# GNN layer kernel in raw Bass: gating the residual-row loads behind the edge loop, plus reworked pass count, gather issue and partial-sum transpose

A Trainium2 kernel in raw Bass, reviewed for correctness before it was run.

## The reference

~~~python
import numpy as np
import jax
import jax.numpy as jnp
def _softmax(x, axis=-1):
    return jax.nn.softmax(x, axis=axis)
def _gelu(x):
    return jax.nn.gelu(x, approximate=True)
def _silu(x):
    return jax.nn.silu(x)
def _sigmoid(x):
    return jax.nn.sigmoid(x)
def _layernorm(x, axis=-1, eps=1e-05):
    m = jnp.mean(x, axis=axis, keepdims=True)
    v = jnp.var(x, axis=axis, keepdims=True)
    return (x - m) / jnp.sqrt(v + eps)
def _scatter_add(tgt, idx, src, axis=0):
    return tgt.at[idx].add(src)
def _segment_sum(src, seg, n):
    return jax.ops.segment_sum(src, seg, n)
kernel_name = 'mk_gnn_preln_d1_gnn_r8_6d8190'
def setup_inputs(seed: int=0):
    np.random.seed(seed)
    _w = jnp.asarray
    def _rec_inputs():
        import jax
        import jax.numpy as jnp
        _gk = jax.random.key(seed)
        x = -0.0006008 + 1.001 * jax.random.normal(jax.random.fold_in(_gk, 1), (6250, 256), jnp.float32)
        _s = jax.random.randint(jax.random.fold_in(_gk, 2), (50000,), 0, 6250, jnp.int32)
        _d = jax.random.randint(jax.random.fold_in(_gk, 3), (50000,), 0, 6250, jnp.int32)
        _loop = jnp.arange(6250, dtype=jnp.int32)
        src = jnp.concatenate([_s, _d, _loop])
        dst = jnp.concatenate([_d, _s, _loop])
        _o = jnp.argsort(dst, stable=True)
        src = src[_o]
        dst = dst[_o]
        edge_attr_256 = -0.000128692 + 0.999872 * jax.random.normal(jax.random.fold_in(_gk, 12), (106250, 256), jnp.float32)
        return (x, src, dst, edge_attr_256)
    x, src, dst, edge_attr_256 = _rec_inputs()
    def _L0_gnn_setup():
        import jax, jax.numpy as jnp
        import numpy as np
        N_NODES = 1250
        N_EDGES = 20000
        D_IN = 256
        D_EDGE = 256
        D_HID = 256
        D_OUT = 256
        key = jax.random.key(seed)
        ks = jax.random.split(key, 12)
        s = 1.0 / np.sqrt(D_IN)
        se = 1.0 / np.sqrt(D_EDGE)
        sh = 1.0 / np.sqrt(D_HID)
        return {'nfeat': jax.random.normal(ks[0], (N_NODES, D_IN), dtype=jnp.float32), 'efeat': jax.random.normal(ks[1], (N_EDGES, D_EDGE), dtype=jnp.float32), 'src': jax.random.randint(ks[2], (N_EDGES,), 0, N_NODES, dtype=jnp.int32), 'dst': jax.random.randint(ks[3], (N_EDGES,), 0, N_NODES, dtype=jnp.int32), 'Wq': jax.random.uniform(ks[4], (D_IN, D_HID), jnp.float32, -s, s), 'bq': jax.random.uniform(ks[5], (D_HID,), jnp.float32, -s, s), 'Wk': jax.random.uniform(ks[6], (D_IN, D_HID), jnp.float32, -s, s), 'bk': jax.random.uniform(ks[7], (D_HID,), jnp.float32, -s, s), 'We': jax.random.uniform(ks[8], (D_EDGE, D_HID), jnp.float32, -se, se), 'be': jax.random.uniform(ks[9], (D_HID,), jnp.float32, -se, se), 'Wr': jax.random.uniform(ks[10], (D_HID, D_OUT), jnp.float32, -sh, sh), 'br': jax.random.uniform(ks[11], (D_OUT,), jnp.float32, -sh, sh)}
    _L0_gnn_all = _L0_gnn_setup()
    _L0_gnn_in = {k: v for k, v in _L0_gnn_all.items() if k in ('Wq', 'bq', 'Wk', 'bk', 'We', 'be', 'Wr', 'br')}
    del _L0_gnn_all
    return {'x': x, 'src': src, 'dst': dst, 'edge_attr_256': edge_attr_256, 'L0_gnn_Wq': _L0_gnn_in['Wq'], 'L0_gnn_bq': _L0_gnn_in['bq'], 'L0_gnn_Wk': _L0_gnn_in['Wk'], 'L0_gnn_bk': _L0_gnn_in['bk'], 'L0_gnn_We': _L0_gnn_in['We'], 'L0_gnn_be': _L0_gnn_in['be'], 'L0_gnn_Wr': _L0_gnn_in['Wr'], 'L0_gnn_br': _L0_gnn_in['br']}
def reference(x, src, dst, edge_attr_256, L0_gnn_Wq, L0_gnn_bq, L0_gnn_Wk, L0_gnn_bk, L0_gnn_We, L0_gnn_be, L0_gnn_Wr, L0_gnn_br):
    import jax
    import jax.numpy as jnp
    def _L0_gnn_ref(nfeat, efeat, src, dst, Wq, bq, Wk, bk, We, be, Wr, br):
        import jax, jax.numpy as jnp
        import numpy as np
        N_NODES = 1250
        N_EDGES = 20000
        D_IN = 256
        D_EDGE = 256
        D_HID = 256
        D_OUT = 256
        n_nodes = nfeat.shape[0]
        eq = nfeat @ Wq + bq
        ek = nfeat @ Wk + bk
        e = efeat @ We + be
        m = jax.nn.relu(eq[dst] + ek[src] + e)
        ft = jax.ops.segment_sum(m, dst, num_segments=n_nodes)
        return ft @ Wr + br
    h = jnp.maximum(_layernorm(x, axis=-1), 0.0)
    x = x + _L0_gnn_ref(h, edge_attr_256, src, dst, L0_gnn_Wq, L0_gnn_bq, L0_gnn_Wk, L0_gnn_bk, L0_gnn_We, L0_gnn_be, L0_gnn_Wr, L0_gnn_br)
    return x
_drawn_inputs = setup_inputs
def setup_inputs(seed=0):
    import zlib
    import numpy as np
    out = dict(_drawn_inputs(seed))
    spreads = {}
    factors = {'L0_gnn_br': 6.673}
    for name, (base, spread) in spreads.items():
        noise = np.random.default_rng([zlib.crc32(name.encode()), seed]).standard_normal(out[name].shape)
        drawn = base * np.exp(spread * noise) if base else spread * noise
        out[name] = jnp.asarray(drawn.astype(out[name].dtype))
    for name, factor in factors.items():
        out[name] = (out[name] * factor).astype(out[name].dtype)
    return out
~~~

## The kernel before

This version failed with a data race:

~~~text
RaceCondition: Single-core race (core 0)
WRITE(k_rows) without proper synchronization with prior op READ(k_rows) which is DVE instruction #1406, but this WRITE is only synchronized with DVE instructions through #1398. The current op is SDMA packets on HWDGE queue of SP (qSPDynamicHW) engines 0,1,2,3,4,5,6,7,8,9,10,11,12,13,14,15 (#1002 on engine 0).
Prior Instruction I-1568 : DVE TensorTensor wait:S[m_lo_ready]>=R[DVE_tmp_1459] out=[dt.float32@pre_set+1024:[[2048, 128], [1, 1024]]] in=[dt.float32@p_edge_set+1024:[[2048, 128], [1, 1024]], dt.float32@k_rows_set+3072:[[4096, 128], [1, 1024]]] op=AluOpType.add  update:S[pre_ready]++1
Current Instruction I-400 :  SP DMACopy out=[dt.float32@k_rows_set+3072:[[4096, 128], [1, 256]]] in=[dt.float32@in_x_set:[[256, 128], [1, 256]]] queue=qSPDynamicHW mode=Copy oob_is_err=True cce_op=AluOpType.bypass single_packet=False ant_dge_precooked=True  update:S[xo_loaded_0]+=16
~~~

~~~python
import numpy as np
import concourse.bass as bass
from concourse import mybir
from contextlib import ExitStack
LANES = 128
NODES = 6250
EDGES = 106250
D = 256
HALVES = D // LANES
BLOCKS = 50
ROWS = BLOCKS * LANES
TILES = 4
GROUP = TILES * LANES
GROUPS = -(-EDGES // GROUP)
UNROLL = 4
BODIES = GROUPS // UNROLL
CHUNKS = 2
GPART = GROUPS // CHUNKS
WIN = 48
PASSES = -(-NODES // WIN)
NO_NODE = -1
FAR = 1 << 20
EPS = 1e-5
XPARTS = 5
XPART = BLOCKS // XPARTS
NRING = 2
assert GROUPS % UNROLL == 0 and GROUPS % CHUNKS == 0 and PASSES * WIN <= ROWS
def gnn_program(nc, x, dst_groups, dst_lanes, src_lanes, edges, Wq, bq, Wk, bk, We, be, Wr, br, out):
    F32, F32R = mybir.dt.float32, mybir.dt.float32r
    I32, I16 = mybir.dt.int32, mybir.dt.int16
    ALU, ACT, AX = mybir.AluOpType, mybir.ActivationFunctionType, mybir.AxisListType
    k_table = nc.dram_tensor("k_table", (ROWS, D), F32, kind="Internal").ap()
    q_table = nc.dram_tensor("q_table", (2, ROWS, D), F32R, kind="Internal").ap()
    rel_table = nc.dram_tensor("rel_table", (GROUPS, GROUP), I16, kind="Internal").ap()
    range_table = nc.dram_tensor("range_table", (2, GROUPS), F32, kind="Internal").ap()
    x_blocks = x.rearrange("(b p) d -> b p d", p=LANES)
    out_blocks = out.rearrange("(b p) d -> b p d", p=LANES)
    k_blocks = k_table.rearrange("(b p) d -> b p d", p=LANES)
    q_blocks = q_table.rearrange("s (b p) d -> s b p d", p=LANES)
    ctx = ExitStack()
    with ctx:
        def sb(name, shape, dt):
            return ctx.enter_context(nc.sbuf_tensor(name, shape, dt))
        def pb(name, shape):
            return ctx.enter_context(nc.psum_tensor(name, shape, F32))
        def sem(name):
            return ctx.enter_context(nc.semaphore(name))
        ident = sb("ident", [LANES, LANES], F32)
        window_cols = sb("window_cols", [LANES, PASSES * WIN], I16)
        lane_raw = sb("lane_raw", [2 * WIN, PASSES], F32)
        lane_wrap = sb("lane_wrap", [2 * WIN, 1], F32)
        lane_node = sb("lane_node", [2 * WIN, PASSES], F32)
        lane_id = sb("lane_id", [2 * WIN, 1], F32)
        src_idx = sb("src_idx", [LANES, GROUPS, TILES], I32)
        dst_idx = sb("dst_idx", [LANES, GROUPS, TILES], I32)
        rel_idx = sb("rel_idx", [LANES, GROUPS, TILES], F32)
        rel_g = sb("rel_g", [GPART, CHUNKS, GROUP], I16)
        top_g = sb("top_g", [GPART, CHUNKS], F32)
        low_g = sb("low_g", [GPART, CHUNKS], F32)
        win_g = sb("win_g", [GPART, CHUNKS], F32)
        ranges = sb("ranges", [LANES, 2, GROUPS], F32)
        spans = sb("spans", [LANES, GROUPS], F32)
        span = sb("span", [LANES, 1], F32)
        narrow = sb("narrow", [LANES, 1], F32)
        win_f = sb("win_f", [LANES, GROUPS], F32)
        win_tab = sb("win_tab", [LANES, GROUPS], I32)
        n_pass = sb("n_pass", [LANES, 1], I32)
        w_hi = sb("w_hi", [LANES, HALVES, 2 * D], F32R)
        w_lo = sb("w_lo", [LANES, HALVES, 2 * D], F32R)
        we_hi = sb("we_hi", [LANES, HALVES, D], F32R)
        we_lo = sb("we_lo", [LANES, HALVES, D], F32R)
        wr_hi = sb("wr_hi", [LANES, HALVES, D], F32R)
        wr_lo = sb("wr_lo", [LANES, HALVES, D], F32R)
        bias = sb("bias", [LANES, 2 * D], F32)
        bias_e = sb("bias_e", [LANES, D], F32)
        bias_r = sb("bias_r", [LANES, D], F32)
        stats = sb("stats", [LANES, BLOCKS, 6], F32)
        norm = sb("norm", [LANES, 6, BLOCKS], F32)
        mean2, diff, var, root, rstd, shift = (norm[:, i, :] for i in range(6))
        hn = sb("hn", [LANES, NRING, D], F32)
        hT_hi = sb("hT_hi", [LANES, NRING, D], F32R)
        hT_lo = sb("hT_lo", [LANES, NRING, D], F32R)
        kq = sb("kq", [LANES, NRING, 2 * D], F32)
        q_hi = sb("q_hi", [LANES, NRING, D], F32R)
        q_lo = sb("q_lo", [LANES, NRING, D], F32R)
        ft = sb("ft", [LANES, HALVES, ROWS], F32)
        edge = sb("edge", [LANES, 4, HALVES, GROUP], F32)
        edge_hi = sb("edge_hi", [LANES, 2, HALVES, GROUP], F32R)
        edge_lo = sb("edge_lo", [LANES, 2, HALVES, GROUP], F32R)
        k_rows = sb("k_rows", [LANES, 4, TILES, D], F32)
        idx = sb("idx", [LANES, 4, TILES], I32)
        q_win = sb("q_win", [2 * WIN, 4, D], F32R)
        rel_row = sb("rel_row", [2 * WIN, 4, GROUP], I16)
        pick = sb("pick", [2 * WIN, 2, GROUP], F32R)
        send = sb("send", [LANES, 2, TILES, LANES], F32R)
        pre = sb("pre", [LANES, 2, TILES * D], F32)
        m_hi = sb("m_hi", [LANES, 2, TILES * D], F32R)
        m_lo = sb("m_lo", [LANES, 2, TILES * D], F32R)
        x_all = ft[:].rearrange("p h r -> p (h r)").rearrange("p (b d) -> p b d", d=D)
        xo = k_rows[:, 3, 0:NRING]
        dst_g = pre[0:GPART, 0, :].bitcast(I32).rearrange("p (c e) -> p c e", c=CHUNKS)
        dst_f = pre[0:GPART, 1, :].rearrange("p (c e) -> p c e", c=CHUNKS)
        w_raw = k_rows[:, 0].rearrange("p t d -> p (t d)").rearrange("p (h n) -> p h n", h=HALVES)
        we_raw = k_rows[:, 1, 0:HALVES]
        wr_raw = k_rows[:, 2, 0:HALVES]
        part = sb("part", [WIN, 2, D], F32)
        p_edge = pb("p_edge", [LANES, 2, TILES * D])
        p_sum = pb("p_sum", [LANES, 2, 512])
        p_turn = pb("p_turn", [LANES, 2, 512])
        s_dst = sem("dst_loaded")
        s_lanes = sem("lanes_loaded")
        s_wload = sem("weights_loaded")
        s_range = sem("range_stored")
        s_ranges = sem("ranges_loaded")
        s_rel = sem("rel_stored")
        s_prep = sem("prep_step")
        s_tab = sem("window_table_ready")
        s_wsplit = sem("weights_split")
        s_zero = sem("zeroed")
        s_const = sem("constants_ready")
        s_x = [sem(f"x_loaded_{c}") for c in range(XPARTS)]
        s_norm = sem("layernorm_step")
        s_var = sem("variance_ready")
        s_root = sem("deviation_ready")
        s_shift = sem("scale_and_shift_ready")
        s_stats = sem("row_statistics_ready")
        s_cleared = sem("ft_cleared")
        s_hn = sem("hn_ready")
        s_hT = sem("h_transposed")
        s_hhi = sem("hT_hi_ready")
        s_hlo = sem("hT_lo_ready")
        s_kqp = sem("kq_product_done")
        s_kq = sem("kq_ready")
        s_qhi = sem("q_hi_ready")
        s_qlo = sem("q_lo_ready")
        s_store = [sem(f"tables_stored_{u}") for u in range(NRING)]
        s_edge = [sem(f"edge_loaded_{u}") for u in range(UNROLL)]
        s_row = [sem(f"rel_row_loaded_{u}") for u in range(UNROLL)]
        s_win = [sem(f"q_window_loaded_{u}") for u in range(UNROLL)]
        s_rows = [sem(f"k_rows_gathered_{u}") for u in range(UNROLL)]
        s_idx = sem("idx_ready")
        s_ehi = sem("edge_hi_ready")
        s_elo = sem("edge_lo_ready")
        s_pick = sem("pick_ready")
        s_send = sem("send_ready")
        s_prod = sem("edge_product_done")
        s_pre = sem("pre_ready")
        s_mhi = sem("m_hi_ready")
        s_mlo = sem("m_lo_ready")
        s_sum = sem("sum_done")
        s_part = sem("part_ready")
        s_turn = sem("part_transposed")
        s_ft = sem("ft_added")
        s_xo = [sem(f"xo_loaded_{u}") for u in range(NRING)]
        s_fhi = sem("ft_hi_ready")
        s_flo = sem("ft_lo_ready")
        s_outp = sem("out_product_done")
        s_xbr = sem("x_plus_br_ready")
        s_fin = sem("out_ready")
        s_out = [sem(f"out_stored_{u}") for u in range(NRING)]
        def after(eng, semaphore, n):
            if isinstance(n, int) and n < 0:
                return
            eng.wait_ge(semaphore, n + 1)
        def stored(eng, b, u):
            if isinstance(b, int) and b < NRING:
                return
            eng.wait_ge(s_store[u], 3 * 16 // NRING * (b - u))
        def visit(it, u):
            body, slot = it + u // UNROLL, u % UNROLL
            return body, slot, body * UNROLL + slot, body // BODIES, body % BODIES
        def window_start(eng, w, ps):
            return nc.s_assert_within(eng.snap(w + ps * WIN), 0, ROWS - WIN, skip_runtime_bounds_check_because=(
                "either there is one pass, or the window table is all zeros"))
        def passes_of(eng):
            eng.wait_ge(s_tab, 1)
            return eng.value_load(n_pass[0:1, 0:1], min_val=1, max_val=PASSES) * BODIES
        block = ctx.enter_context(nc.Block())
        @block.sync
        def _(sp):
            sp.dma_start(dst_g[:], dst_groups.rearrange("(p c) e -> p c e", c=CHUNKS)).then_inc(s_dst, 16)
            for c in range(XPARTS):
                blocks = slice(c * XPART, (c + 1) * XPART)
                sp.dma_start(x_all[:, blocks, :], x_blocks[blocks].rearrange("b p d -> p b d")).then_inc(s_x[c], 16)
            for w_ap, dst in ((Wk, w_raw[:, :, 0:D]), (Wq, w_raw[:, :, D:2 * D])):
                sp.dma_start(dst, w_ap.rearrange("(h p) n -> p h n", p=LANES)).then_inc(s_wload, 16)
            sp.dma_start(we_raw[:], We.rearrange("(h p) n -> p h n", p=LANES)).then_inc(s_wload, 16)
            sp.dma_start(wr_raw[:], Wr.rearrange("(h p) n -> p h n", p=LANES)).then_inc(s_wload, 16)
            for b_ap, dst in ((bk, bias[:, 0:D]), (bq, bias[:, D:2 * D]), (be, bias_e[:]), (br, bias_r[:])):
                sp.dma_start(dst, b_ap.rearrange("(a n) -> a n", a=1).to_broadcast([LANES, D]))\
                    .then_inc(s_wload, 16)
            sp.dma_start(dst_idx[:], dst_lanes).then_inc(s_lanes, 16)
            sp.dma_start(src_idx[:], src_lanes).then_inc(s_lanes, 16)
            sp.wait_ge(s_prep, 4)
            sp.dma_start(range_table[0].rearrange("(p c) -> p c", c=CHUNKS), low_g[:]).then_inc(s_range, 16)
            sp.dma_start(range_table[1].rearrange("(p c) -> p c", c=CHUNKS), top_g[:]).then_inc(s_range, 16)
            sp.wait_ge(s_range, 32)
            sp.dma_start(ranges[:], range_table.unsqueeze(0).to_broadcast([LANES, 2, GROUPS]))\
                .then_inc(s_ranges, 16)
            def store_tables(b, u):
                after(sp, s_kq, b)
                after(sp, s_qhi, b)
                after(sp, s_qlo, b)
                def at(t):
                    return t[b] if isinstance(b, int) else t[bass.ds(b, 1)].rearrange("a p d -> (a p) d")
                sp.dma_start(at(k_blocks), kq[:, u, 0:D]).then_inc(s_store[u], 16)
                sp.dma_start(at(q_blocks[0]).bitcast(F32), q_hi[:, u, :].bitcast(F32)).then_inc(s_store[u], 16)
                sp.dma_start(at(q_blocks[1]).bitcast(F32), q_lo[:, u, :].bitcast(F32)).then_inc(s_store[u], 16)
            def load_edge(it, u):
                body, slot, n, _, gb = visit(it, u)
                after(sp, s_ehi, n - 4)
                after(sp, s_elo, n - 4)
                g = gb * UNROLL + slot
                src = edges[g] if isinstance(g, int) else edges[bass.ds(g, 1)].rearrange("a p h e -> (a p) h e")
                sp.dma_start(edge[:, slot], src).then_inc(s_edge[slot], 16)
            for u in range(UNROLL):
                load_edge(0, u)
            sp.wait_ge(s_prep, 13)
            sp.dma_start(rel_table.rearrange("(p c) e -> p c e", c=CHUNKS), rel_g[:]).then_inc(s_rel, 16)
            with sp.Fori(0, BLOCKS // NRING) as it:
                for u in range(NRING):
                    store_tables(NRING * it + u, u)
            def load_row(it, u):
                body, slot, n, _, gb = visit(it, u)
                after(sp, s_pick, n - 4)
                g = gb * UNROLL + slot
                sp.dma_start(rel_row[:, slot, :], rel_table[bass.ds(g, 1), :].to_broadcast([2 * WIN, GROUP]))\
                    .then_inc(s_row[slot], 16)
            def load_window(it, u):
                body, slot, n, ps, gb = visit(it, u)
                g = gb * UNROLL + slot
                w = sp.value_load(win_tab[0:1, bass.ds(g, 1)], min_val=0, max_val=NODES - WIN)
                w0 = window_start(sp, w, ps)
                after(sp, s_prod, n - 4)
                for s in range(2):
                    sp.dma_start(q_win[s * WIN:(s + 1) * WIN, slot, :].bitcast(F32),
                                 q_table[s, bass.ds(w0, WIN), :].bitcast(F32)).then_inc(s_win[slot], 16)
            sp.wait_ge(s_rel, 16)
            for u in range(UNROLL):
                load_row(0, u)
            bodies = passes_of(sp)
            for u in range(NRING):
                sp.wait_ge(s_store[u], 16 * 3 * (BLOCKS // NRING))
            for u in range(UNROLL):
                load_window(0, u)
            with sp.Fori(1, bodies) as it:
                for u in range(UNROLL):
                    load_edge(it, u)
                    load_row(it, u)
                    load_window(it, u)
            def load_xo(b, u):
                after(sp, s_xbr, b - NRING)
                src = x_blocks[b] if isinstance(b, int) else x_blocks[bass.ds(b, 1)].rearrange("a p d -> (a p) d")
                sp.dma_start(xo[:, u, :], src).then_inc(s_xo[u], 16)
            def store_out(b, u):
                after(sp, s_fin, b)
                dst = out_blocks[b] if isinstance(b, int) else out_blocks[bass.ds(b, 1)].rearrange("a p d -> (a p) d")
                sp.dma_start(dst, hn[:, u, :]).then_inc(s_out[u], 16)
            load_xo(0, 0)
            load_xo(1, 1)
            with sp.Fori(0, BLOCKS // NRING - 1) as it:
                for u in range(NRING):
                    load_xo(NRING * it + NRING + u, u)
                    store_out(NRING * it + u, u)
            for b in range(BLOCKS - NRING, BLOCKS):
                store_out(b, b % NRING)
            for u in range(NRING):
                sp.wait_ge(s_out[u], 16 * (BLOCKS // NRING))
        @block.gpsimd
        def _(pool):
            nc.gpsimd.memset(ident[:], 0.0).then_inc(s_zero, 1)
            nc.gpsimd.iota(lane_raw[:], pattern=[[WIN, PASSES]], base=0, channel_multiplier=1,
                           allow_small_or_imprecise_dtypes=True).then_inc(s_const, 1)
            nc.gpsimd.iota(lane_id[:], pattern=[[0, 1]], base=0, channel_multiplier=1,
                           allow_small_or_imprecise_dtypes=True).then_inc(s_const, 1)
            pool.wait_ge(s_zero, 1)
            nc.gpsimd.affine_select(out=ident[:], in_=ident[:], compare_op=ALU.not_equal, fill=1.0, base=0,
                                    pattern=[[-1, LANES]], channel_multiplier=1).then_inc(s_const, 1)
            nc.gpsimd.iota(window_cols[:], pattern=[[1, PASSES * WIN]], base=0, channel_multiplier=0,
                           allow_small_or_imprecise_dtypes=True).then_inc(s_const, 1)
            nc.gpsimd.memset(send[:].bitcast(F32), 0.0).then_inc(s_const, 1)
            def make_q_lo(b, u):
                after(pool, s_qhi, b)
                stored(pool, b, u)
                nc.gpsimd.tensor_tensor(q_lo[:, u, :], kq[:, u, D:2 * D], q_hi[:, u, :].bitcast(F32),
                                        ALU.subtract).then_inc(s_qlo, 1)
            for b in range(NRING):
                make_q_lo(b, b)
            with pool.Fori(1, BLOCKS // NRING) as it:
                for u in range(NRING):
                    make_q_lo(NRING * it + u, u)
            bodies = passes_of(pool)
            for u in range(NRING):
                pool.wait_ge(s_store[u], 48 * (BLOCKS // NRING))
            def gather(it, u):
                _, slot, n, _, _ = visit(it, u)
                after(pool, s_idx, n)
                after(pool, s_pre, n - 4)
                for j in range(TILES):
                    nc.gpsimd.indirect_dma_start(
                        out=k_rows[:, slot, j, :], out_offset=None, in_=k_table,
                        in_offset=bass.IndirectOffsetOnAxis(ap=idx[:, slot, j:j + 1], axis=0),
                    ).then_inc(s_rows[slot], 16)
            for u in range(UNROLL):
                gather(0, u)
            with pool.Fori(1, bodies) as it:
                for u in range(UNROLL):
                    gather(it, u)
            def add_br(b, u):
                pool.wait_ge(s_xo[u], 16 // NRING * (b - u) + 16)
                after(pool, s_fin, b - NRING)
                nc.gpsimd.tensor_tensor(kq[:, u, 0:D], xo[:, u, :], bias_r[:], ALU.add).then_inc(s_xbr, 1)
            for b in range(NRING):
                add_br(b, b)
            with pool.Fori(1, BLOCKS // NRING) as it:
                for u in range(NRING):
                    add_br(NRING * it + u, u)
        @block.scalar
        def _(act):
            act.wait_ge(s_wload, 16 * 8)
            nc.scalar.activation(w_hi[:], w_raw[:], ACT.Copy).then_inc(s_wsplit, 1)
            nc.scalar.activation(we_hi[:], we_raw[:], ACT.Copy).then_inc(s_wsplit, 1)
            nc.scalar.activation(wr_hi[:], wr_raw[:], ACT.Copy).then_inc(s_wsplit, 1)
            act.wait_ge(s_var, 1)
            nc.scalar.activation(root, var, ACT.Sqrt).then_inc(s_root, 1)
            act.wait_ge(s_shift, 1)
            def make_h(b, u):
                after(act, s_hT, b - NRING)
                nc.scalar.activation(hn[:, u, :], x_all[:, bass.ds(b, 1), :].rearrange("p b d -> p (b d)"), ACT.Relu,
                                     bias=shift[:, bass.ds(b, 1)], scale=rstd[:, bass.ds(b, 1)]).then_inc(s_hn, 1)
            def h_hi(b, u):
                after(act, s_hT, b)
                after(act, s_kqp, b - NRING)
                nc.scalar.activation(hT_hi[:, u, :], p_turn[:, u, 0:D], ACT.Copy).then_inc(s_hhi, 1)
            def round_q(b, u):
                after(act, s_kq, b)
                stored(act, b, u)
                nc.scalar.activation(q_hi[:, u, :], kq[:, u, D:2 * D], ACT.Copy).then_inc(s_qhi, 1)
            make_h(0, 0)
            make_h(1, 1)
            h_hi(0, 0)
            with act.Fori(1, BLOCKS // NRING) as it:
                make_h(NRING * it, 0)
                h_hi(NRING * it - 1, 1)
                round_q(NRING * it - 2, 0)
                make_h(NRING * it + 1, 1)
                h_hi(NRING * it, 0)
                round_q(NRING * it - 1, 1)
            h_hi(BLOCKS - 1, 1)
            round_q(BLOCKS - 2, 0)
            round_q(BLOCKS - 1, 1)
            def copy_idx(it, u):
                _, slot, n, _, gb = visit(it, u)
                after(act, s_pre, n - 4)
                nc.scalar.copy(idx[:, slot, :], src_idx[:, bass.ds(gb * UNROLL + slot, 1), :]
                               .rearrange("p a t -> p (a t)")).then_inc(s_idx, 1)
            def edge_high(it, u):
                body, slot, n, _, _ = visit(it, u)
                act.wait_ge(s_edge[slot], 16 * (body + 1))
                after(act, s_prod, n - 2)
                nc.scalar.activation(edge_hi[:, slot % 2], edge[:, slot], ACT.Copy).then_inc(s_ehi, 1)
            def message_high(it, u):
                _, slot, n, _, _ = visit(it, u)
                after(act, s_pre, n)
                after(act, s_sum, n - 2)
                nc.scalar.activation(m_hi[:, slot % 2, :], pre[:, slot % 2, :], ACT.Relu).then_inc(s_mhi, 1)
            def take_sum(it, u):
                _, slot, n, _, _ = visit(it, u)
                after(act, s_sum, n)
                after(act, s_turn, n - 2)
                nc.scalar.activation(part[:, slot % 2, :], p_sum[0:WIN, slot % 2, 0:D], ACT.Copy)\
                    .then_inc(s_part, 1)
            def steps(it, first=False, last=False):
                for u in range(UNROLL):
                    if not (first and u == 0):
                        take_sum(it, u - 1)
                    if not (last and u + 3 >= UNROLL):
                        copy_idx(it, u + 3)
                    if not (last and u + 2 >= UNROLL):
                        edge_high(it, u + 2)
                    message_high(it, u)
            act.wait_ge(s_lanes, 32)
            for u in range(3):
                copy_idx(0, u)
            for u in range(2):
                edge_high(0, u)
            bodies = passes_of(act)
            steps(0, first=True)
            with act.Fori(1, bodies - 1) as it:
                steps(it)
            steps(bodies - 1, last=True)
            take_sum(bodies, -1)
            def ft_high(b, u):
                after(act, s_outp, b - NRING)
                src = ft[:, :, bass.ds(b * LANES, LANES)]
                nc.scalar.activation(hT_hi[:, u, :].rearrange("p (h n) -> p h n", h=HALVES), src, ACT.Copy)\
                    .then_inc(s_fhi, 1)
            act.wait_ge(s_ft, bodies * UNROLL)
            for u in range(NRING):
                ft_high(u, u)
            with act.Fori(1, BLOCKS // NRING) as it:
                for u in range(NRING):
                    ft_high(NRING * it + u, u)
        @block.vector
        def _(dve):
            linked = {}
            def link(ins, chain=s_prep):
                linked[chain.name] = linked.get(chain.name, 0) + 1
                ins.then_inc(chain, 1)
                dve.wait_ge(chain, linked[chain.name])
            dve.wait_ge(s_dst, 16)
            link(nc.vector.tensor_reduce(top_g[:], dst_g[:], axis=AX.X, op=ALU.max))
            link(nc.vector.tensor_scalar(dst_f[:], dst_g[:], 0.0, float(FAR), ALU.is_lt, ALU.mult))
            link(nc.vector.tensor_tensor(dst_f[:], dst_f[:], dst_g[:], ALU.add))
            link(nc.vector.tensor_reduce(low_g[:], dst_f[:], axis=AX.X, op=ALU.min))
            for c in range(XPARTS):
                dve.wait_ge(s_x[c], 16)
                with dve.Fori(c * XPART, (c + 1) * XPART) as b:
                    last = nc.vector.bn_stats(stats[:, bass.ds(b, 1), :].rearrange("p b s -> p (b s)"),
                                              x_all[:, bass.ds(b, 1), :].rearrange("p b d -> p (b d)"))
                    last.then_inc(s_stats, 1)
            dve.wait_ge(s_stats, BLOCKS)
            link(nc.vector.tensor_tensor(mean2, stats[:, :, 1], stats[:, :, 4], ALU.add), s_norm)
            link(nc.vector.tensor_tensor(diff, stats[:, :, 1], stats[:, :, 4], ALU.subtract), s_norm)
            link(nc.vector.tensor_tensor(diff, diff, diff, ALU.mult), s_norm)
            link(nc.vector.tensor_tensor(var, stats[:, :, 2], stats[:, :, 5], ALU.add), s_norm)
            link(nc.vector.scalar_tensor_tensor(var, diff, D / 4.0, var, ALU.mult, ALU.add), s_norm)
            nc.vector.tensor_scalar(var, var, 1.0 / D, EPS, ALU.mult, ALU.add).then_inc(s_var, 1)
            dve.wait_ge(s_root, 1)
            link(nc.vector.reciprocal(rstd, root), s_norm)
            link(nc.vector.tensor_tensor(diff, rstd, rstd, ALU.mult), s_norm)
            link(nc.vector.tensor_tensor(diff, diff, var, ALU.mult), s_norm)
            link(nc.vector.tensor_scalar(diff, diff, -0.5, 1.5, ALU.mult, ALU.add), s_norm)
            link(nc.vector.tensor_tensor(rstd, rstd, diff, ALU.mult), s_norm)
            link(nc.vector.tensor_tensor(shift, mean2, rstd, ALU.mult), s_norm)
            nc.vector.tensor_scalar(shift, shift, -0.5, None, ALU.mult).then_inc(s_shift, 1)
            dve.wait_ge(s_wload, 16 * 8)
            nc.vector.tensor_tensor(bias[:, D:2 * D], bias[:, D:2 * D], bias_e[:], ALU.add).then_inc(s_wsplit, 1)
            dve.wait_ge(s_wsplit, 4)
            nc.vector.tensor_tensor(w_lo[:], w_raw[:], w_hi[:].bitcast(F32), ALU.subtract).then_inc(s_wsplit, 1)
            nc.vector.tensor_tensor(we_lo[:], we_raw[:], we_hi[:].bitcast(F32), ALU.subtract).then_inc(s_wsplit, 1)
            nc.vector.tensor_tensor(wr_lo[:], wr_raw[:], wr_hi[:].bitcast(F32), ALU.subtract).then_inc(s_wsplit, 1)
            dve.wait_ge(s_wsplit, 7)
            def h_lo(b, u):
                after(dve, s_hhi, b)
                after(dve, s_kqp, b - NRING)
                nc.vector.tensor_tensor(hT_lo[:, u, :], p_turn[:, u, 0:D], hT_hi[:, u, :].bitcast(F32),
                                        ALU.subtract).then_inc(s_hlo, 1)
            def add_bias(b, u):
                after(dve, s_kqp, b)
                stored(dve, b, u)
                nc.vector.tensor_tensor(kq[:, u, :], p_sum[:, u, :], bias[:], ALU.add).then_inc(s_kq, 1)
            h_lo(0, 0)
            h_lo(1, 1)
            add_bias(0, 0)
            dve.wait_ge(s_ranges, 16)
            link(nc.vector.tensor_tensor(spans[:], ranges[:, 1, :], ranges[:, 0, :], ALU.subtract))
            link(nc.vector.tensor_reduce(span[:], spans[:], axis=AX.X, op=ALU.max))
            link(nc.vector.tensor_scalar(narrow[:], span[:], float(WIN - 1), None, ALU.is_le))
            link(nc.vector.tensor_scalar(win_f[:], ranges[:, 0, :], float(NODES - WIN), narrow[:], ALU.min, ALU.mult))
            link(nc.vector.tensor_scalar(win_g[:], low_g[:], float(NODES - WIN), narrow[0:GPART, :],
                                         ALU.min, ALU.mult))
            link(nc.vector.tensor_copy(win_tab[:], win_f[:]))
            link(nc.vector.tensor_scalar(n_pass[:], narrow[:], float(1 - PASSES), float(PASSES), ALU.mult, ALU.add))
            for c in range(CHUNKS):
                link(nc.vector.tensor_scalar(rel_g[:, c, :], dst_g[:, c, :], win_g[:, c:c + 1], None, ALU.subtract))
            dve.wait_ge(s_const, 2)
            link(nc.vector.tensor_scalar(lane_wrap[:], lane_id[:], float(WIN), float(WIN), ALU.is_ge, ALU.mult))
            nc.vector.tensor_scalar(lane_node[:], lane_raw[:], lane_wrap[:], None, ALU.subtract).then_inc(s_tab, 1)
            dve.wait_ge(s_lanes, 32)
            link(nc.vector.tensor_tensor(rel_idx[:], dst_idx[:],
                                         win_f[:].unsqueeze(2).to_broadcast([LANES, GROUPS, TILES]), ALU.subtract))
            dve.wait_ge(s_tab, 1)
            with dve.Fori(1, BLOCKS // NRING) as it:
                h_lo(NRING * it, 0)
                add_bias(NRING * it - 1, 1)
                h_lo(NRING * it + 1, 1)
                add_bias(NRING * it, 0)
            add_bias(BLOCKS - 1, 1)
            def edge_low(it, u):
                body, slot, n, _, _ = visit(it, u)
                after(dve, s_ehi, n)
                after(dve, s_prod, n - 2)
                nc.vector.tensor_tensor(edge_lo[:, slot % 2], edge[:, slot], edge_hi[:, slot % 2].bitcast(F32),
                                        ALU.subtract).then_inc(s_elo, 1)
            def make_pick(it, u):
                body, slot, n, ps, _ = visit(it, u)
                dve.wait_ge(s_row[slot], 16 * (body + 1))
                after(dve, s_prod, n - 2)
                nc.vector.tensor_scalar(pick[:, slot % 2, :], rel_row[:, slot, :], lane_node[:, bass.ds(ps, 1)],
                                        None, ALU.is_equal).then_inc(s_pick, 1)
            def make_send(it, u):
                body, slot, n, ps, gb = visit(it, u)
                after(dve, s_sum, n - 2)
                rel = rel_idx[:, bass.ds(gb * UNROLL + slot, 1), :].rearrange("p a t -> p (a t)")
                nc.vector.tensor_tensor(
                    send[:, slot % 2, :, 0:WIN], rel.unsqueeze(2).to_broadcast([LANES, TILES, WIN]),
                    window_cols[:, bass.ds(ps * WIN, WIN)].unsqueeze(1).to_broadcast([LANES, TILES, WIN]),
                    ALU.is_equal).then_inc(s_send, 1)
            def add_rows(it, u):
                body, slot, n, _, _ = visit(it, u)
                after(dve, s_prod, n)
                dve.wait_ge(s_rows[slot], 16 * TILES * (body + 1))
                after(dve, s_mlo, n - 2)
                nc.vector.tensor_tensor(pre[:, slot % 2, :], p_edge[:, slot % 2, :],
                                        k_rows[:, slot].rearrange("p t d -> p (t d)"), ALU.add).then_inc(s_pre, 1)
            def message_low(it, u):
                _, slot, n, _, _ = visit(it, u)
                after(dve, s_mhi, n)
                after(dve, s_sum, n - 2)
                nc.vector.scalar_tensor_tensor(m_lo[:, slot % 2, :], pre[:, slot % 2, :], 0.0,
                                               m_hi[:, slot % 2, :].bitcast(F32), ALU.max, ALU.subtract)\
                    .then_inc(s_mlo, 1)
            def add_sum(it, u):
                _, slot, n, ps, gb = visit(it, u)
                w = dve.value_load(win_tab[0:1, bass.ds(gb * UNROLL + slot, 1)], min_val=0, max_val=NODES - WIN)
                w0 = window_start(dve, w, ps)
                after(dve, s_turn, n)
                after(dve, s_ft, n - 1)
                window = ft[:, :, bass.ds(w0, WIN)]
                nc.vector.tensor_tensor(window, window,
                                        p_turn[:, slot % 2, 0:HALVES * WIN].rearrange("p (h n) -> p h n", h=HALVES),
                                        ALU.add).then_inc(s_ft, 1)
            def steps(it, first=False, last=False):
                for u in range(UNROLL):
                    add_rows(it, u)
                    if not (last and u + 2 >= UNROLL):
                        edge_low(it, u + 2)
                        make_pick(it, u + 2)
                    make_send(it, u)
                    message_low(it, u)
                    if not (first and u == 0):
                        add_sum(it, u - 1)
            dve.wait_ge(s_const, 5)
            after(dve, s_hn, BLOCKS - 1)
            for u in range(2):
                edge_low(0, u)
                make_pick(0, u)
            nc.vector.memset(ft[:], 0.0).then_inc(s_cleared, 1)
            dve.wait_ge(s_cleared, 1)
            bodies = passes_of(dve)
            steps(0, first=True)
            with dve.Fori(1, bodies - 1) as it:
                steps(it)
            steps(bodies - 1, last=True)
            add_sum(bodies - 1, UNROLL - 1)
            def ft_low(b, u):
                after(dve, s_fhi, b)
                after(dve, s_outp, b - NRING)
                nc.vector.tensor_tensor(hT_lo[:, u, :].rearrange("p (h n) -> p h n", h=HALVES),
                                        ft[:, :, bass.ds(b * LANES, LANES)],
                                        hT_hi[:, u, :].bitcast(F32).rearrange("p (h n) -> p h n", h=HALVES),
                                        ALU.subtract).then_inc(s_flo, 1)
            def finish(b, u):
                after(dve, s_outp, b)
                after(dve, s_xbr, b)
                if not isinstance(b, int) or b >= NRING:
                    dve.wait_ge(s_out[u], 16 // NRING * (b - u))
                nc.vector.tensor_tensor(hn[:, u, :], p_sum[:, u, 0:D], kq[:, u, 0:D], ALU.add).then_inc(s_fin, 1)
            dve.wait_ge(s_ft, bodies * UNROLL)
            for u in range(NRING):
                ft_low(u, u)
            for u in range(NRING):
                finish(u, u)
                ft_low(NRING + u, u)
            with dve.Fori(1, BLOCKS // NRING - 1) as it:
                for u in range(NRING):
                    finish(NRING * it + u, u)
                    ft_low(NRING * it + NRING + u, u)
            for u in range(NRING):
                finish(BLOCKS - NRING + u, u)
        @block.tensor
        def _(pe):
            def split_product(target, a_hi, a_lo, b_hi, b_lo, stop=True):
                for h in range(HALVES):
                    for n, (a, b) in enumerate(((a_hi, b_hi), (a_hi, b_lo), (a_lo, b_hi))):
                        ins = nc.tensor.matmul(target, a(h), b[:, h, :], start=(h == 0 and n == 0),
                                               stop=(stop and h == HALVES - 1 and n == 2))
                return ins
            def turn_h(b, u):
                after(pe, s_hn, b)
                after(pe, s_hlo, b - NRING)
                for h in range(HALVES):
                    ins = nc.tensor.transpose(p_turn[:, u, h * LANES:(h + 1) * LANES],
                                              hn[:, u, h * LANES:(h + 1) * LANES], ident[:])
                ins.then_inc(s_hT, 1)
            def node_product(b, u):
                after(pe, s_hhi, b)
                after(pe, s_hlo, b)
                after(pe, s_kq, b - NRING)
                split_product(p_sum[:, u, :], lambda h: hT_hi[:, u, h * LANES:(h + 1) * LANES],
                              lambda h: hT_lo[:, u, h * LANES:(h + 1) * LANES], w_hi, w_lo).then_inc(s_kqp, 1)
            pe.wait_ge(s_const, 3)
            turn_h(0, 0)
            pe.wait_ge(s_wsplit, 7)
            turn_h(1, 1)
            node_product(0, 0)
            with pe.Fori(1, BLOCKS // NRING) as it:
                turn_h(NRING * it, 0)
                node_product(NRING * it - 1, 1)
                turn_h(NRING * it + 1, 1)
                node_product(NRING * it, 0)
            node_product(BLOCKS - 1, 1)
            def edge_product(it, u):
                body, slot, n, _, _ = visit(it, u)
                after(pe, s_ehi, n)
                after(pe, s_elo, n)
                after(pe, s_pick, n)
                pe.wait_ge(s_win[slot], 32 * (body + 1))
                after(pe, s_pre, n - 2)
                for j in range(TILES):
                    target = p_edge[:, slot % 2, j * D:(j + 1) * D]
                    tile = slice(j * LANES, (j + 1) * LANES)
                    split_product(target, lambda h: edge_hi[:, slot % 2, h, tile],
                                  lambda h: edge_lo[:, slot % 2, h, tile], we_hi, we_lo, stop=False)
                    ins = nc.tensor.matmul(target, pick[:, slot % 2, tile], q_win[:, slot, :],
                                           start=False, stop=True)
                ins.then_inc(s_prod, 1)
            def turn_part(it, u):
                _, slot, n, _, _ = visit(it, u)
                after(pe, s_part, n)
                after(pe, s_ft, n - 2)
                for h in range(HALVES):
                    ins = nc.tensor.transpose(p_turn[:, slot % 2, h * WIN:(h + 1) * WIN],
                                              part[:, slot % 2, h * LANES:(h + 1) * LANES], ident[0:WIN, 0:WIN])
                ins.then_inc(s_turn, 1)
            def window_sum(it, u):
                _, slot, n, _, _ = visit(it, u)
                after(pe, s_send, n)
                after(pe, s_mhi, n)
                after(pe, s_mlo, n)
                after(pe, s_part, n - 2)
                for j in range(TILES):
                    for m in (m_hi, m_lo):
                        ins = nc.tensor.matmul(p_sum[:, slot % 2, 0:D], send[:, slot % 2, j, :],
                                               m[:, slot % 2, j * D:(j + 1) * D],
                                               start=(j == 0 and m is m_hi), stop=(j == TILES - 1 and m is m_lo))
                ins.then_inc(s_sum, 1)
            def steps(it, first=False, last=False):
                for u in range(UNROLL):
                    if not (last and u + 1 >= UNROLL):
                        edge_product(it, u + 1)
                    if not (first and u == 0):
                        turn_part(it, u - 1)
                    window_sum(it, u)
            bodies = passes_of(pe)
            edge_product(0, 0)
            steps(0, first=True)
            with pe.Fori(1, bodies - 1) as it:
                steps(it)
            steps(bodies - 1, last=True)
            turn_part(bodies - 1, UNROLL - 1)
            def out_product(b, u):
                after(pe, s_fhi, b)
                after(pe, s_flo, b)
                after(pe, s_fin, b - NRING)
                split_product(p_sum[:, u, 0:D], lambda h: hT_hi[:, u, h * LANES:(h + 1) * LANES],
                              lambda h: hT_lo[:, u, h * LANES:(h + 1) * LANES], wr_hi, wr_lo).then_inc(s_outp, 1)
            for u in range(NRING):
                out_product(u, u)
            with pe.Fori(1, BLOCKS // NRING) as it:
                for u in range(NRING):
                    out_product(NRING * it + u, u)
def kernel(x, src, dst, edge_attr_256, L0_gnn_Wq, L0_gnn_bq, L0_gnn_Wk, L0_gnn_bk, L0_gnn_We, L0_gnn_be,
           L0_gnn_Wr, L0_gnn_br):
    import concourse.bacc as bacc
    from concourse.bass_utils import run_bass_kernel_spmd
    padded = GROUPS * GROUP
    x_rows = np.zeros((ROWS, D), np.float32)
    x_rows[:NODES] = x
    src_all = np.zeros((padded,), np.int32)
    src_all[:EDGES] = src
    dst_all = np.full((padded,), NO_NODE, np.int32)
    dst_all[:EDGES] = dst
    edge_all = np.zeros((padded, D), np.float32)
    edge_all[:EDGES] = edge_attr_256
    by_lane = lambda a: np.ascontiguousarray(a.reshape(GROUPS, TILES, LANES).transpose(2, 0, 1))
    arrays = {
        "x": x_rows,
        "dst_groups": dst_all.reshape(GROUPS, GROUP),
        "dst_lanes": by_lane(dst_all),
        "src_lanes": by_lane(src_all),
        "edges": np.ascontiguousarray(edge_all.reshape(GROUPS, GROUP, HALVES, LANES).transpose(0, 3, 2, 1)),
        "Wq": L0_gnn_Wq, "bq": L0_gnn_bq, "Wk": L0_gnn_Wk, "bk": L0_gnn_bk,
        "We": L0_gnn_We, "be": L0_gnn_be, "Wr": L0_gnn_Wr, "br": L0_gnn_br,
    }
    arrays = {f"in_{name}": np.ascontiguousarray(a) for name, a in arrays.items()}
    nc = bacc.Bacc("TRN2", target_bir_lowering=False, num_devices=1)
    args = [nc.dram_tensor(name, a.shape, mybir.dt.from_np(a.dtype), kind="ExternalInput").ap()
            for name, a in arrays.items()]
    out = nc.dram_tensor("out_rows", (ROWS, D), mybir.dt.float32, kind="ExternalOutput").ap()
    gnn_program(nc, *args, out)
    result = run_bass_kernel_spmd(nc, [arrays], core_ids=[0])
    return result.results[0]["out_rows"][:NODES]
~~~

## The change

The kernel computes layernorm, relu, node projections, a windowed gather and segment-sum over 208 edge groups, and an output projection with residual, on hand-synchronised engines. This version makes the sync engine wait until every message group has consumed its gathered rows before it loads residual rows into the buffer they share. It stores the number of additional passes, so the trip count is at least one pass. It also has the gather queue raise a semaphore once its waits are met, and it transposes full 128x128 blocks of the partial sums.

~~~diff
--- before.py
+++ after.py
@@ -63,9 +63,9 @@
         span = sb("span", [LANES, 1], F32)
         narrow = sb("narrow", [LANES, 1], F32)
         win_f = sb("win_f", [LANES, GROUPS], F32)
         win_tab = sb("win_tab", [LANES, GROUPS], I32)
-        n_pass = sb("n_pass", [LANES, 1], I32)
+        more_passes = sb("more_passes", [LANES, 1], I32)
         w_hi = sb("w_hi", [LANES, HALVES, 2 * D], F32R)
         w_lo = sb("w_lo", [LANES, HALVES, 2 * D], F32R)
         we_hi = sb("we_hi", [LANES, HALVES, D], F32R)
         we_lo = sb("we_lo", [LANES, HALVES, D], F32R)
@@ -102,9 +102,9 @@
         dst_f = pre[0:GPART, 1, :].rearrange("p (c e) -> p c e", c=CHUNKS)
         w_raw = k_rows[:, 0].rearrange("p t d -> p (t d)").rearrange("p (h n) -> p h n", h=HALVES)
         we_raw = k_rows[:, 1, 0:HALVES]
         wr_raw = k_rows[:, 2, 0:HALVES]
-        part = sb("part", [WIN, 2, D], F32)
+        part = sb("part", [LANES, 2, D], F32)
         p_edge = pb("p_edge", [LANES, 2, TILES * D])
         p_sum = pb("p_sum", [LANES, 2, 512])
         p_turn = pb("p_turn", [LANES, 2, 512])
         s_dst = sem("dst_loaded")
@@ -137,8 +137,9 @@
         s_edge = [sem(f"edge_loaded_{u}") for u in range(UNROLL)]
         s_row = [sem(f"rel_row_loaded_{u}") for u in range(UNROLL)]
         s_win = [sem(f"q_window_loaded_{u}") for u in range(UNROLL)]
         s_rows = [sem(f"k_rows_gathered_{u}") for u in range(UNROLL)]
+        s_go = sem("gathers_may_start")
         s_idx = sem("idx_ready")
         s_ehi = sem("edge_hi_ready")
         s_elo = sem("edge_lo_ready")
         s_pick = sem("pick_ready")
@@ -173,9 +174,9 @@
             return nc.s_assert_within(eng.snap(w + ps * WIN), 0, ROWS - WIN, skip_runtime_bounds_check_because=(
                 "either there is one pass, or the window table is all zeros"))
         def passes_of(eng):
             eng.wait_ge(s_tab, 1)
-            return eng.value_load(n_pass[0:1, 0:1], min_val=1, max_val=PASSES) * BODIES
+            return eng.value_load(more_passes[0:1, 0:1], min_val=0, max_val=PASSES - 1) * BODIES + BODIES
         block = ctx.enter_context(nc.Block())
         @block.sync
         def _(sp):
             sp.dma_start(dst_g[:], dst_groups.rearrange("(p c) e -> p c e", c=CHUNKS)).then_inc(s_dst, 16)
@@ -255,8 +256,9 @@
             def store_out(b, u):
                 after(sp, s_fin, b)
                 dst = out_blocks[b] if isinstance(b, int) else out_blocks[bass.ds(b, 1)].rearrange("a p d -> (a p) d")
                 sp.dma_start(dst, hn[:, u, :]).then_inc(s_out[u], 16)
+            sp.wait_ge(s_pre, bodies * UNROLL)
             load_xo(0, 0)
             load_xo(1, 1)
             with sp.Fori(0, BLOCKS // NRING - 1) as it:
                 for u in range(NRING):
@@ -295,8 +297,9 @@
             def gather(it, u):
                 _, slot, n, _, _ = visit(it, u)
                 after(pool, s_idx, n)
                 after(pool, s_pre, n - 4)
+                pool.sem_inc(s_go, 1)
                 for j in range(TILES):
                     nc.gpsimd.indirect_dma_start(
                         out=k_rows[:, slot, j, :], out_offset=None, in_=k_table,
                         in_offset=bass.IndirectOffsetOnAxis(ap=idx[:, slot, j:j + 1], axis=0),
@@ -367,9 +370,9 @@
             def take_sum(it, u):
                 _, slot, n, _, _ = visit(it, u)
                 after(act, s_sum, n)
                 after(act, s_turn, n - 2)
-                nc.scalar.activation(part[:, slot % 2, :], p_sum[0:WIN, slot % 2, 0:D], ACT.Copy)\
+                nc.scalar.activation(part[:, slot % 2, :], p_sum[:, slot % 2, 0:D], ACT.Copy)\
                     .then_inc(s_part, 1)
             def steps(it, first=False, last=False):
                 for u in range(UNROLL):
                     if not (first and u == 0):
@@ -460,9 +463,10 @@
             link(nc.vector.tensor_scalar(win_f[:], ranges[:, 0, :], float(NODES - WIN), narrow[:], ALU.min, ALU.mult))
             link(nc.vector.tensor_scalar(win_g[:], low_g[:], float(NODES - WIN), narrow[0:GPART, :],
                                          ALU.min, ALU.mult))
             link(nc.vector.tensor_copy(win_tab[:], win_f[:]))
-            link(nc.vector.tensor_scalar(n_pass[:], narrow[:], float(1 - PASSES), float(PASSES), ALU.mult, ALU.add))
+            link(nc.vector.tensor_scalar(more_passes[:], narrow[:], float(1 - PASSES), float(PASSES - 1),
+                                         ALU.mult, ALU.add))
             for c in range(CHUNKS):
                 link(nc.vector.tensor_scalar(rel_g[:, c, :], dst_g[:, c, :], win_g[:, c:c + 1], None, ALU.subtract))
             dve.wait_ge(s_const, 2)
             link(nc.vector.tensor_scalar(lane_wrap[:], lane_id[:], float(WIN), float(WIN), ALU.is_ge, ALU.mult))
@@ -517,11 +521,10 @@
                 w0 = window_start(dve, w, ps)
                 after(dve, s_turn, n)
                 after(dve, s_ft, n - 1)
                 window = ft[:, :, bass.ds(w0, WIN)]
-                nc.vector.tensor_tensor(window, window,
-                                        p_turn[:, slot % 2, 0:HALVES * WIN].rearrange("p (h n) -> p h n", h=HALVES),
-                                        ALU.add).then_inc(s_ft, 1)
+                turned = p_turn[:, slot % 2, 0:D].rearrange("p (h n) -> p h n", h=HALVES)[:, :, 0:WIN]
+                nc.vector.tensor_tensor(window, window, turned, ALU.add).then_inc(s_ft, 1)
             def steps(it, first=False, last=False):
                 for u in range(UNROLL):
                     add_rows(it, u)
                     if not (last and u + 2 >= UNROLL):
@@ -620,10 +623,10 @@
                 _, slot, n, _, _ = visit(it, u)
                 after(pe, s_part, n)
                 after(pe, s_ft, n - 2)
                 for h in range(HALVES):
-                    ins = nc.tensor.transpose(p_turn[:, slot % 2, h * WIN:(h + 1) * WIN],
-                                              part[:, slot % 2, h * LANES:(h + 1) * LANES], ident[0:WIN, 0:WIN])
+                    ins = nc.tensor.transpose(p_turn[:, slot % 2, h * LANES:(h + 1) * LANES],
+                                              part[:, slot % 2, h * LANES:(h + 1) * LANES], ident[:])
                 ins.then_inc(s_turn, 1)
             def window_sum(it, u):
                 _, slot, n, _, _ = visit(it, u)
                 after(pe, s_send, n)
~~~

## The check

The check is the build for the chip, then a run in the instruction-level simulator with its race detector on. The run must end, and the outputs must be finite and agree with the reference within bounds. The ways it can end:

A. it passes
B. a data race: two accesses to the same memory (SBUF, PSUM or DRAM) that nothing orders, a PSUM bank conflict among them
C. a semaphore race: a wait that different increments can meet, or an increment or clear that is not ordered with a wait and can change what the wait sees
D. deadlock or hang: instructions wait on each other for ever, whether the build finds the cycle, the simulator stops, or the run times out
E. NaN or inf turns up in an output or on the way
F. wrong values: finite, but they differ from the reference by more than the check allows
G. a read of memory that was never written or still holds another tile's data, or an access out of bounds
H. the build refuses the kernel: no space, an operand or instruction that the hardware rules do not allow, or a check of the builder such as low-precision accumulation
I. the chip stops the program with an error

## The review, before the run

**The reported race.** `xo = k_rows[:, 3, 0:NRING]` aliases gather slot 3. The last reader there is `add_rows` at n=207. `s_pre` rises once per `add_rows`, so it ends at 52*4 = 208. The new `sp.wait_ge(s_pre, bodies * UNROLL)` waits for 208 before `load_xo(0, 0)`. The gather's DMA writes are covered too: DVE waits `s_rows[slot]` at `16 * TILES * (body + 1)` before raising `s_pre`. Weight staging uses slots 0 to 2 only.

**Deadlock from the new wait.** SP has by then issued every edge, row and window load. The remaining `add_rows` need only PE, ACT, Pool and those loads. Pool waits on `s_xo` only after its last gather. No cycle.

**Pass count.** `more_passes` is -130*narrow + 130, so 0 or 130, and `bodies` is 52 or 6812. About 17 edges per node puts a 512-edge group near 30 nodes, well inside 48, so one pass runs. In the last step body = 51, ps = 0, gb = 51. The largest ps is 6811//52 = 130, inside `lane_node`. It is still the eleventh `s_prep` link, so `sp.wait_ge(s_prep, 13)` still means both `rel_g` writes.

**Last trip.** ACT's `copy_idx` and `edge_high` end at n=207. DVE's `add_sum` count reaches 208, matching the `s_ft` waits. PE ends with `turn_part` at n=207.

**Full transpose.**
- `send` is zeroed over all 128 columns, and PE writes all 128 partitions of `p_sum`, so `part` rows 48 to 127 are finite zeros.
- Each half lands in `p_turn` at h*128. `turned` reads columns 0:48 of each half, giving feature by node as `ft` expects. 256 columns fit one bank.
- `part` is reused after `s_turn` n-2, `p_turn` after `s_ft` n-2, and `p_sum` after `s_part` n-2.
- SBUF bytes per partition are unchanged.

**`s_go`.** It is raised after both gather waits, and nothing waits on it. The Pool stream stays in order, so the four indirect DMAs still follow those waits. It reaches 208. About 71 semaphores are in use, against the 256 on the core, of which some are reserved.

**The tail, which deserves the least trust**, because the old run stopped before it:
- `xo`: `load_xo(b)` waits for `s_xbr` from b-2. `add_br` waits 8*(b-u)+16, exactly 16 per load of that slot.
- `kq`: Pool first waits `s_store[u]` at 1200, so table stores have finished reading. Later reuse waits `s_fin` b-2.
- `hT_hi`, `hT_lo`: `ft_high` and `ft_low` wait `s_outp` b-2. PE waited for `s_flo` b-2, so the DVE reads of `hT_hi` are covered transitively. The first two writes follow the edge loop, long after `s_kqp`.
- `p_sum`: the final `turn_part` waits for the last `s_part`. After that, `out_product` waits `s_fin` b-2.
- `hn`: `finish(b)` waits `s_out[u]` at 8*(b-u). For b=48 that is 384, or 24 stores, and SP's loop issues 24 per slot before the last two.
- DVE order is `ft_low` 0 and 1, then `finish` and `ft_low` interleaved. The loop covers `finish` 2 to 47 and `ft_low` 4 to 49, then `finish` 48 and 49. Fifty of each.

**Numerics.** Products use hi/lo splits with three terms, and the deviation gets a Newton step. The variance merge uses D/4 = 64, right for two halves of 128. Padded edges carry dst -1, which matches no window column. Padded x rows have variance EPS, so they stay finite.

**Residual doubts.** One is an untested builder path, `pool.sem_inc` or the affine trip expression. The other is a hazard in the unexecuted tail. No line supports either.

A 0.79, B 0.07, C 0.02, D 0.03, E 0.01, F 0.03, G 0.01, H 0.03, I 0.01

Forecast: A

## The result

The version passed the check.

## Why

**The earlier race and the wait that closes it.** The failed run names a write by SP, `out=[dt.float32@k_rows_set+3072...]`, with `update:S[xo_loaded_0]`. That is `load_xo(0, 0)`, writing slot 3 through `xo = k_rows[:, 3, 0:NRING]`.

The read it raced with can be counted out. DVE issues 188 data instructions through the `ft` memset, 23 in the first body and 24 in each later one but the last. Bodies 0 to 49 therefore end at #1387. In body 50, `message_low` for n=201 is #1398 and `add_rows` for n=203 is #1406, exactly the two numbers in the message.

They match the old ordering. SP's last `load_window` waited only for the edge product of n=203. Before that product, PE had run `window_sum` for n=201, which waits for `message_low` of n=201. Nothing carried SP past that point, so the slot-3 reads at n=203 and n=207 were both open.

The new line is `sp.wait_ge(s_pre, bodies * UNROLL)`. `add_rows` raises `s_pre` once per group, 52 × 4 = 208 times. The value 208 therefore means every read of the gathered rows in `k_rows` is done. It covers the gathers too, because `add_rows` first waits on `s_rows[slot]`.

- One less would leave n=207 open. One more would hang, since no further increment comes (not run).
- `s_prod` would not serve: PE raises it for n=207 before `add_rows` of n=207 reads `k_rows`, since that read waits for it.

**One pass.** The count also shows that 52 bodies ran: with 6812, SP's last loads would have met far higher DVE numbers. The new `value_load(...) * BODIES + BODIES` gives the same 52, from 0 more passes.

**The full transpose.** PE now transposes all 128 partitions of `part`, and rows 48 to 127 are written. Three lines see to that:
- `send` is zeroed whole.
- `dve.wait_ge(s_const, 5)` puts that memset before any `make_send`, and PE follows through `s_send`.
- `take_sum` copies all of `p_sum[:, slot % 2, 0:D]`.

Zeroing only the first 48 columns would have left `window_sum` reading columns of `send` that nothing had written (not run). The halves now start 128 columns apart, and `turned` splits `0:D` before taking `0:WIN`. Keeping the old `0:HALVES * WIN` slice would have taken columns 48 to 95 of the first half, which are zeros, as the second half, so features 128 to 255 would have received no sums (not run).

**The tail.** The failed run stopped at its first load; this run completes it. Each `xo` slot reload waits for `s_xbr` of b-2. `kq` is reused only after 1200 on each `s_store[u]`. `finish` waits `16 // NRING * (b - u)` on `s_out[u]`, one 16 per earlier store of that slot.

**Not settled.** No wait uses `s_go`, and the one run without it, the failed one, stopped at the race above, so whether it matters is unknown. The same holds for the wider transpose and the new pass-count form: no run shows the old forms failing. The 131-pass path is not run.

## On a chip

The pass leaves open how the rounding of the hi/lo float32r products and the `Sqrt` table behave on silicon. The Trainium skill's page "ScalarE: Activation LUTs" gives `Sqrt` a loose error budget; the code follows it with a correction step on `rstd`. For the float32r products nothing is shown.

## The review in hindsight

The forecast was right. The deciding step was to name the alias and count it: the last reader of slot 3 is `add_rows` at n=207, and `s_pre` "ends at 52*4 = 208". It then checked that the same value covers the gather writes and that SP's new wait closes no cycle. Going through the tail wait by wait was also needed, because the failed run had never got beyond its start.

Two steps were thinner than they could have been. "About 17 edges per node puts a 512-edge group near 30 nodes" is an average, while the pass count depends on the widest of 208 groups. Counting DVE instructions up to #1406 in the printed message settles it, and shows that the reported read was n=203. The other is that "`send` is zeroed over all 128 columns" names no ordering. The closing line is `dve.wait_ge(s_const, 5)`, whose fifth increment is that memset.

## What to carry to other kernels

When a buffer is used again under another name, check that the new writer is ordered after the last read of each earlier reader, directly or transitively, and that every earlier write is ordered before it too, for example because a reader had waited for it. A wait on an engine that does not read the buffer covers no more of the reads than that engine had itself waited for before its increment. If a race message gives instruction numbers, count them out: they can show which trip the reported access belongs to and how far the old waits reached. When an operand is widened to all partitions, find who writes the added rows and what orders that write.
